# A change to a kernel

A Trainium2 kernel in raw Bass. Each change is traced through the code before it is run; then its result is given, and at the end why.

## The inputs

From the reference program:

~~~python
kernel_name = 'mk_adaln_d2_jaxref_r8_ab4df4'
~~~

The reference program's inputs, by name, type and shape:

~~~text
L0_attn_x: float32 [4, 1024, 128]
L0_attn_Wi: float32 [512, 128]
L0_attn_conv_w: float32 [256, 1, 4]
L0_attn_conv_b: float32 [256]
L0_attn_Wx: float32 [96, 256]
L0_attn_Wdt: float32 [256, 64]
L0_attn_bdt: float32 [256]
L0_attn_A_log: float32 [256, 16]
L0_attn_Dp: float32 [256]
L0_attn_Wo: float32 [128, 256]
L0_ffn_router_w: float32 [8, 128]
L0_ffn_w_gate: float32 [8, 256, 128]
L0_ffn_w_up: float32 [8, 256, 128]
L0_ffn_w_down: float32 [8, 128, 256]
L0_c: float32 [4, 128]
L0_wmod: float32 [128, 768]
L1_attn_W_in: float32 [128, 772]
L1_attn_conv_w: float32 [512, 4]
L1_attn_conv_b: float32 [512]
L1_attn_dt_bias: float32 [4]
L1_attn_A_log: float32 [4]
L1_attn_D: float32 [4]
L1_attn_rms_w: float32 [256]
L1_attn_W_out: float32 [256, 128]
L1_attn_ln_g: float32 [128]
L1_attn_ln_b: float32 [128]
L1_ffn_gate_w: float32 [8, 128]
L1_ffn_gate_b: float32 [8]
L1_ffn_expert_bias: float32 [8]
L1_ffn_w1: float32 [8, 128, 512]
L1_ffn_b1: float32 [8, 512]
L1_ffn_w2: float32 [8, 512, 128]
L1_ffn_b2: float32 [8, 128]
L1_c: float32 [4, 128]
L1_wmod: float32 [128, 768]
~~~

## The kernel

This version passes the check below. Parts that the changes do not touch are left out, as marked.

~~~python
from contextlib import ExitStack
import concourse.bass as bass
from concourse import mybir
ALU = mybir.AluOpType
ACT = mybir.ActivationFunctionType
F32 = mybir.dt.float32
BF16 = mybir.dt.bfloat16
F16 = mybir.dt.float16
AX = mybir.AxisListType.X
P = 128
NBATCH = 4
SEQ = 1024
TOKENS = NBATCH * SEQ
TILES = TOKENS // P
BT = SEQ // P
COL = 512
NCOL = SEQ // COL
TAPS = 4
PAD = TAPS - 1
EPS = 1e-5
JITTER = 0.01
D_IN = 256
HALVES = D_IN // P
N0 = 16
RANK = 64
F0 = 256
NE = 8
# ... lines 28 to 38 left out
               "fetched3 fetched4 fetched5 fetched6 fetched7 stored0 stored1")
ROUTE_SEMS = "step chosen_done counted marked taken split spot_step"
# ... lines 41 to 47 stand in the diff
    pool_products = [0]
    for g in range(TOTAL):
        vector_products.append(vector_products[-1] + (0 if on_pool(g) else 2))
        pool_products.append(pool_products[-1] + (1 if on_pool(g) else 0))
# ... lines 52 to 58 stand in the diff
    kept_by_pool = lambda g: half_of(g) == 0 and on_pool(g)
    kept_by_act = lambda g: half_of(g) == 0 and not on_pool(g)
# ... lines 61 to 63 left out
        pool_kept.append(pool_kept[-1] + (1 if kept_by_pool(g) else 0))
    FIRST_LOW, FIRST_V, FIRST_SOFT, FIRST_SUM, FIRST_U = 1, 2, 5, 7, 8
# ... lines 66 to 72 stand in the diff
    TAPPED = SCALED + TAPS
# ... lines 74 to 83 stand in the diff
            if s == FIRST_LOW:
                out += [("low", 0, 1)]
            if FIRST_V <= s < FIRST_V + HALVES:
                out += [("v", 0, HALVES + s - FIRST_V)]
            for n in FIRST_TURN:
                if FIRST_TURN[n] <= s < FIRST_TURN[n] + 2:
# ... lines 90 to 114 left out
    read = lambda *key: place[key] + 1
    with ExitStack() as ctx:
        sb = lambda name, shape, dt=F32: ctx.enter_context(nc.sbuf_tensor("ma_" + name, shape, dt))
        sem = lambda name: m.kept.enter_context(nc.semaphore("ma_" + name))
        y_ps = ctx.enter_context(nc.psum_tensor("y_ps", [P, HALVES, COL], F32))
# ... lines 120 to 124 left out
        delta = [sb(f"delta{r}", [P, HALVES, SEQ]) for r in range(2)]
        u = [sb(f"u{r}", [P, HALVES, SEQ]) for r in range(2)]
        low = sb("low", [RANK + 2 * N0, SEQ])
        row_b = [sb(f"row_b{i}", [P, COL]) for i in range(BS)]
        row_c = [sb(f"row_c{i}", [P, COL]) for i in range(CS)]
        bu = [sb(f"bu{i}", [P, HALVES, COL]) for i in range(BUS)]
# ... lines 131 to 137 stand in the diff
        rows = [nc.dram_tensor(f"bc_rows{b}", (2 * N0, SEQ), F32).ap() for b in range(NBATCH)]
        first_x, mod_loaded, taps_loaded, x_loaded, rest_loaded = (
            sem(n) for n in "first_x mod_loaded taps_loaded x_loaded rest_loaded".split())
        mod_done, prep, act_prep, pool_prep, xn_done, rows_moved = (
            sem(n) for n in "mod_done prep act_prep pool_prep xn_done rows_moved".split())
        (piece_done, piece_read, silu_done, z_silu_done, soft_step, ln_done, delta_done, u_done, stored, bu_done,
         decay_done, scan_done, product_done, pool_product_done, acc_done, yg_done, out_done, x_done, wo_done,
         counted, chain, var_log, rstd_done, shift_done, hat_done, logits_done, logits_read, act_carry,
         pool_carry) = (
            sem(n) for n in ("piece_done piece_read silu_done z_silu_done soft_step ln_done delta_done u_done stored "
                             "bu_done decay_done scan_done product_done pool_product_done acc_done yg_done out_done "
                             "x_done wo_done counted chain var_log rstd_done shift_done hat_done logits_done "
                             "logits_read act_carry pool_carry").split())
        loaded_b = [sem(f"loaded_b{i}") for i in range(BS)]
        loaded_c = [sem(f"loaded_c{i}") for i in range(CS)]
        block = ctx.enter_context(nc.Block())
# ... lines 154 to 164 stand in the diff
        size = m.lnb_gate[0:NBATCH].rearrange("b (l g) d -> b l g d", l=2)
        xn = [h[0], h[HS - 1]]
# ... lines 167 to 178 left out
        def _(sp):
            def store(b):
                sp.wait_ge(piece_read, read("low", b, NCOL - 1))
                sp.dma_start(rows[b], low[RANK:RANK + 2 * N0, :]).then_inc(stored, 16)
            def store_half(c):
                sp.wait_ge(piece_read, read("low", 0, c))
# ... lines 185 to 203 left out
            def store_rows(b):
                sp.wait_ge(piece_read, read("back", b, 1))
                sp.dma_start(m.xs[0][b * SEQ:(b + 1) * SEQ, :].rearrange("(t p) d -> p t d", p=P), hat[:]
                             ).then_inc(m.rows_stored, 16)
# ... lines 208 to 217 left out
            def load(dst, src, s):
                sp.dma_start(dst, src).then_inc(s, 16)
# ... lines 220 to 231 left out
            load(dp0[:], a["dp0"], taps_loaded)
            for b in range(1, NBATCH):
                load_x(b, range(BT), x_loaded)
            load(m.wz0[:], a["L0_WiT"][:, D_IN:2 * D_IN], rest_loaded)
            load(m.wo0[:], a["L0_WoT"].rearrange("(j p) n -> p j n", p=P), rest_loaded)
            load(wmod[1], a["L1_wmod"], rest_loaded)
# ... lines 238 to 246 stand in the diff
            load(m.count[:], a["count"].partition_broadcast(P), rest_loaded)
            store_half(0)
# ... lines 249 to 267 left out
            for g in range(TOTAL):
# ... lines 269 to 279 left out
                if g == UNITS + 16:
# ... lines 281 to 293 stand in the diff
        def _(pe):
            def project(bank, weights, b, c, taps):
                for k in taps:
                    mm = pe.matmul(bank, weights(k), m.hT[:, b, c * COL + k:c * COL + k + COL],
                                   start=(k == taps[0]), stop=(k == taps[-1]))
                return mm
            def wait_x(b, c):
                if b + c == 0:
                    pe.wait_ge(piece_read, read("x", 0, 1))
                else:
                    pe.wait_ge(silu_done, 2 * b + c)
            def columns(bank, l):
# ... lines 306 to 354 left out
            def skip(b, c):
                if b + c > 0:
                    pe.wait_ge(yg_done, 2 * b + c)
                else:
                    pe.wait_ge(piece_read, read("mod", 0, 2))
                    pe.wait_ge(prep, DIAGONAL)
# ... lines 361 to 363 left out
            def add_state(g):
                if g % N0 == 0:
                    skip(g // UNITS, half_of(g))
                for j in range(HALVES):
# ... lines 368 to 371 left out
                    mm = pe.matmul(y_ps[:, j, :], m.ident[:], h[g % HS][:, j, :], start=False, stop=True,
                                   skip_group_check=True)
# ... lines 374 to 383 stand in the diff
                    pe.wait_ge(logits_read, b)
                for t in range(COL // P):
                    tok = slice(c * COL + t * P, c * COL + (t + 1) * P)
                    for j in range(HALVES):
                        mm = pe.matmul(piece[:, t * P:(t + 1) * P], sz[:, j, tok], wo[:, b, j, :], start=(j == 0),
                                       stop=(j == 1))
                mm.then_inc(out_done, 1)
            def logits(b):
                pe.wait_ge(piece_read, read("back", b, 1))
# ... lines 393 to 396 left out
            pe.wait_ge(prep, CLEARED + 1)
            for _ in range(WARM):
                pe.matmul(piece[:, 0:P], m.ones[:], m.ones[:], start=True, stop=True)
            pe.wait_ge(act_prep, SILU_C)
            pe.wait_ge(mod_loaded, 48)
            columns(y_ps[:, 1, :], 0).then_inc(mod_done, 1)
            for key in early_keys:
                bank, before = first_banks[key]
                if before is not None:
                    pe.wait_ge(piece_read, read(*before))
                if key == ("x", 0, 0):
                    pe.wait_ge(prep, CLEARED)
                    pe.wait_ge(prep, TAPPED)
                if key == ("turn", 1, 1):
                    pe.wait_ge(prep, SCALED)
                if key == ("low", 0, 0):
                    pe.wait_ge(taps_loaded, 16 * 8)
                if key == ("mod", 0, 0):
                    pe.wait_ge(rest_loaded, 16 * 13)
                make(key, bank)
            for b in range(NBATCH):
                for s in range(UNITS):
                    if s == OUT[0]:
# ... lines 420 to 422 left out
                    for key in pieces(b, s):
# ... lines 424 to 433 stand in the diff
            add_state(TOTAL - 2)
            add_state(TOTAL - 1)
            project_out(NBATCH - 1, 1)
        @block.scalar
        def _(act):
            def soften(b, c):
                r = b % 2
                act.wait_ge(piece_read, read("v", b, 2 * c + 1))
                act.activation(u[r][:, :, col(c)], u[r][:, :, col(c)], ACT.Exp, scale=-1.0).then_inc(soft_step, 1)
            def soften_log(b, c):
                r = b % 2
                act.wait_ge(soft_step, 2 * b + c + 1)
                act.activation(u[r][:, :, col(c)], u[r][:, :, col(c)], ACT.Ln, bias=1.0).then_inc(ln_done, 1)
            def read_piece(key):
                kind, b, i = key
                bank = bank_of(key)
                act.wait_ge(piece_done, place[key] + 1)
                if kind in ("turn", "hat"):
                    sub = int(kind == "hat")
                    ins = act.activation(m.hT[:, b, PAD + i * COL:PAD + (i + 1) * COL], bank, ACT.Identity,
                                         bias=m.shift[:, 0, sub, b:b + 1], scale=m.scale[:, 0, sub, b:b + 1])
                elif kind == "back":
                    ins = act.activation(hat[:, i * (BT // 2):(i + 1) * (BT // 2), :],
                                         bank.rearrange("p (t d) -> p t d", t=BT // 2), ACT.Copy)
                elif kind == "x":
                    j, c = halves[i]
                    if 2 * b + c >= XS:
                        act.wait_ge(u_done, 2 * b + c - XS + 1)
                    ins = act.activation(xp(b, c)[:, j, :], bank, ACT.Identity if b + c > 0 else ACT.Silu,
                                         bias=m.cb0[:, j:j + 1])
                elif kind == "z":
                    j, c = halves[i]
                    ins = act.activation(sz[:, j, col(c)], bank, ACT.Copy)
                elif kind == "low":
                    if b > 0:
                        act.wait_ge(stored, 16 * (b + 1))
                    ins = act.activation(low[:, col(i)], bank[0:RANK + 2 * N0, :], ACT.Copy)
                elif kind == "v":
# ... lines 472 to 478 stand in the diff
                    ins = act.activation(u[r][:, j, col(c)], bank, ACT.Abs, bias=m.bdt0[:, j:j + 1])
                elif kind == "columns":
                    columns = bank[:, 0:4 * NBATCH].rearrange("p (g j b) -> p g j b", g=2, j=2)
                    act.activation(m.shift[:, 1], columns[:, :, 0, :], ACT.Copy)
# ... lines 483 to 494 stand in the diff
                s = 2 * g + j
                if n == 0 and j == 0:
                    act.wait_ge(delta_done, 2 * b + c + 1)
                if s == 0:
                    act.wait_ge(pool_prep, 1)
                if s < DS:
                    act.wait_ge(piece_read, read(*last_use[s]))
                else:
                    before, side = (s - DS) // 2, (s - DS) % 2
                    if on_pool(before):
                        act.wait_ge(scan_done, s - DS + 1)
# ... lines 506 to 567 left out
            act.wait_ge(piece_read, read("x", 0, 3))
            xs = xp(0, 1)
            act.activation(xs[:], xs[:], ACT.Silu).then_inc(silu_done, 1)
            act.preload_act_table_set("natural_log_exp_and_others")
            for b in range(NBATCH):
# ... lines 573 to 578 stand in the diff
                        root(b - 1)
                    if b > 0 and HAT <= s < HAT + BT // 2:
                        make_hat(b - 1, 2 * (s - HAT))
                        make_hat(b - 1, 2 * (s - HAT) + 1)
# ... lines 583 to 591 left out
                    if more and s == X_SILU:
                        act.wait_ge(piece_read, read("x", b + 1, 3))
# ... lines 594 to 597 left out
                    if s == Z_SILU:
                        act.wait_ge(piece_read, read("z", b, 3))
                        for c in range(NCOL):
                            z = sz[:, :, col(c)]
# ... lines 602 to 608 stand in the diff
                    if b == 0 and s == FIRST_SOFT + 1:
                        soften_log(0, 1)
# ... lines 611 to 616 left out
        def _(pool):
            def make_u(b, c):
                r = b % 2
                pool.wait_ge(delta_done, 2 * b + c + 1)
                pool.tensor_tensor(u[r][:, :, col(c)], delta[r][:, :, col(c)], xp(b, c)[:], ALU.mult).then_inc(u_done, 1)
            def make_bu(g):
                b, c = g // UNITS, half_of(g)
                pool.wait_ge(loaded_b[g % BS], 16 * (g // BS + 1))
                pool.wait_ge(u_done, 2 * b + c + 1)
                if g >= BUS:
                    pool.wait_ge(scan_done, 2 * (g - BUS) + 2)
                pool.tensor_tensor(bu[g % BUS][:], u[b % 2][:, :, col(c)], both(row_b[g % BS]), ALU.mult).then_inc(bu_done, 1)
            def times_c(g):
# ... lines 630 to 636 left out
                pool.tensor_tensor(hs[:], hs[:], both(row_c[g % CS]), ALU.mult).then_inc(pool_product_done, 1)
# ... lines 638 to 653 left out
                pool.wait_ge(chain, before + 7)
                pool.tensor_scalar(var[:], var[:], 0.25, EPS, ALU.mult, ALU.add).then_inc(chain, 1)
# ... lines 656 to 675 stand in the diff
                make_bu(g)
            for g in range(TOTAL):
# ... lines 678 to 685 stand in the diff
                    make_bu(g + LEAD)
# ... lines 687 to 695 stand in the diff
        @block.vector
        def _(dve):
            def scan(g, j):
# ... lines 699 to 703 left out
                if on_pool(g) and g >= HS:
                    dve.wait_ge(acc_done, g - HS + 1)
# ... lines 706 to 724 left out
            def gate(b, c):
# ... lines 726 to 737 left out
            def count(t):
                dve.wait_ge(x_done, t // (COL // P) + 1)
                dve.bn_stats(m.stats[:, t, :], m.X[:, t, :]).then_inc(counted, 1)
            def read_logits(b):
                dve.wait_ge(logits_done, b + 1)
                dve.tensor_copy(m.logits[0][:, b * BT * NE:(b + 1) * BT * NE], piece[:, 0:BT * NE]).then_inc(logits_read, 1)
            preps = [CLEARED]
            def then_prep(ins):
                preps[0] += 1
                ins.then_inc(prep, 1)
            def settle():
                dve.wait_ge(prep, preps[0])
            def first_moments(tiles):
# ... lines 751 to 762 left out
                then_prep(dve.scalar_tensor_tensor(v, v, 1.0 / P, d, ALU.mult, ALU.add))
            def normalize(b, t):
                tile = b * BT + t
                dve.tensor_scalar(xn[b][:, t, :], m.X[:, tile, :], mean0[:, tile:tile + 1], rstd0[:, tile:tile + 1],
                                  ALU.subtract, ALU.mult).then_inc(xn_done, 1)
# ... lines 768 to 778 stand in the diff
                elif i == 3:
                    then_prep(dve.tensor_scalar(gates, gates, 0.0, 2.0, ALU.is_ge, ALU.mult))
# ... lines 781 to 794 stand in the diff
            first_moments(slice(0, BT))
            dve.wait_ge(mod_done, 1)
            columns = y_ps[:, 1, 0:4 * NBATCH].rearrange("p (g j b) -> p g j b", g=2, j=2)
            then_prep(dve.tensor_copy(m.shift[:, 0], columns[:, :, 0, :]))
            then_prep(dve.tensor_scalar(m.scale[:, 0], columns[:, :, 1, :], 1.0, None, ALU.add))
            dve.wait_ge(act_prep, FIRST_ROOT)
# ... lines 801 to 812 left out
            dve.wait_ge(act_prep, OTHER_ROOT)
# ... lines 814 to 818 left out
            dve.tensor_tensor(u[0][:, :, col(0)], delta[0][:, :, col(0)], xp(0, 0)[:], ALU.mult).then_inc(u_done, 1)
            for b in range(NBATCH):
                more = b + 1 < NBATCH
                for s in range(UNITS):
# ... lines 823 to 829 left out
                    for c in range(NCOL):
                        of = b - c
                        if of >= 0:
                            if s == GATE[c]:
                                gate(of, c)
                            if s == OUT[c] + 1:
# ... lines 836 to 854 stand in the diff
def route(nc, a, m, layer):
    choices = CHOICES[layer]
    slots = SLOTS[layer]
    tag = f"r{layer}_"
    LAST = NBATCH - 1
# ... lines 860 to 864 left out
    with ExitStack() as ctx:
        sb = lambda name, shape, dt=F32: ctx.enter_context(nc.sbuf_tensor(tag + name, shape, dt))
        sem = lambda name: m.kept.enter_context(nc.semaphore(tag + name))
# ... lines 868 to 891 left out
        done, marks, act_marks = layer + 1, *m.marks_before
        m.marks_before = (marks + own_marks(groups), act_marks + 2 * len(by_act))
# ... lines 894 to 899 stand in the diff
            moment_step, root_step, hat_done, act_hat_done, turned, written, lg_done, back_done, back_read = (
                sem(n) for n in "moment_step root_step hat_done act_hat_done turned written lg_done back_done "
                "back_read".split())
        block = ctx.enter_context(nc.Block())
        @block.tensor
        def _(pe):
            if layer == 0:
                for r in range(2):
                    pe.wait_ge(hat_done if r else act_hat_done, HALF)
                    for t in range(HALF):
                        tr = pe.transpose(hat_ps[r][:, t * P:(t + 1) * P], hat[:, r * HALF + t, :], m.ident[:])
                    tr.then_inc(turned, 1)
                for r in range(2):
                    pe.wait_ge(written, r + 1)
                    for t in range(r * HALF, (r + 1) * HALF):
                        mm = pe.matmul(lg_ps[:, t * NE:(t + 1) * NE], m.hT[:, LAST, PAD + t * P:PAD + (t + 1) * P],
                                       m.router[:], start=True, stop=True)
                mm.then_inc(lg_done, 1)
                for r in range(2):
                    for t in range(r * HALF, (r + 1) * HALF):
                        tr = pe.transpose(hat_ps[r][:, t % HALF * P:(t % HALF + 1) * P],
                                          m.hT[:, LAST, PAD + t * P:PAD + (t + 1) * P], m.ident[:])
                    tr.then_inc(back_done, 1)
            pe.wait_ge(chosen_done, done)
            flat = chosen[:].rearrange("p t e -> p (t e)")
            pe.matmul(ahead_ps[:], m.beforeb[:], flat, start=True, stop=True)
            pe.matmul(total_ps[:], m.onesb[:], flat, start=True, stop=True).then_inc(counted, 1)
            for k in range(choices):
                for t in range(TILES):
                    if t % MARK == 0:
                        g = (k * TILES + t) // MARK
                        pe.wait_ge(marked, marks + own_marks(g + 1))
                        if g in by_act:
                            pe.wait_ge(spot_step, act_marks + 2 * by_act.index(g) + 2)
                    mm = pe.matmul(take_ps[:], at_spot[:, k, t, :], in_slot[:, k, t, :], start=(k + t == 0),
                                   stop=(k == choices - 1 and t == TILES - 1))
            mm.then_inc(taken, 1)
        @block.scalar
        def _(act):
            if layer == 0:
                act.wait_ge(moment_step, 1)
                act.activation(var[:], var[:], ACT.Ln).then_inc(root_step, 1)
                act.wait_ge(root_step, 1)
                act.activation(var[:], var[:], ACT.Exp, scale=-0.5).then_inc(root_step, 1)
                act.wait_ge(moment_step, 2)
                for t in range(HALF):
                    act.activation(hat[:, t, :], m.X[:, LAST * BT + t, :], ACT.Identity, bias=tmp[:, t:t + 1],
                                   scale=var[:, t:t + 1]).then_inc(act_hat_done, 1)
                for r in range(2):
                    act.wait_ge(turned, r + 1)
                    act.activation(m.hT[:, LAST, PAD + r * COL:PAD + (r + 1) * COL], hat_ps[r][:], ACT.Identity,
                                   bias=m.shift[:, 0, 1, LAST:], scale=m.scale[:, 0, 1, LAST:]).then_inc(written, 1)
                for r in range(2):
                    act.wait_ge(back_done, r + 1)
                    act.activation(hat[:, r * HALF:(r + 1) * HALF, :], hat_ps[r][:].rearrange("p (t d) -> p t d", t=HALF),
                                   ACT.Copy).then_inc(back_read, 1)
            act.wait_ge(split, done)
            for i, g in enumerate(by_act):
                k, t0 = divmod(g * MARK, TILES)
                for t in range(t0, t0 + MARK):
                    near = act.activation(at_spot[:, k, t, :], m.counth[:], ACT.Abs, bias=spot_below[:, k, t:t + 1])
                near.then_inc(spot_step, 1)
                act.wait_ge(spot_step, act_marks + 2 * i + 1)
                group = at_spot[:, k, t0:t0 + MARK, :]
                act.activation(group, group, ACT.Relu, scale=-1.0, bias=1.0).then_inc(spot_step, 1)
        @block.vector
        def _(dve):
# ... lines 967 to 991 left out
            def first_of_max(scores, k, T):
                every = [P, T.stop - T.start, NE]
# ... lines 994 to 1043 left out
            for k in range(choices):
                for g in range(TILES // MARK):
# ... lines 1046 to 1049 left out
                    dve.tensor_tensor(in_slot[:, k, T, :], m.counth[:, 0:slots].unsqueeze(1).broadcast_to(B),
                                      slot[:, k, T].unsqueeze(2).broadcast_to(B), ALU.is_equal).then_inc(marked, 1)
                    if of not in by_act:
                        dve.tensor_tensor(at_spot[:, k, T, :], m.counth[:].unsqueeze(1).broadcast_to(A),
                                          spot[:, k, T].unsqueeze(2).broadcast_to(A), ALU.is_equal).then_inc(marked, 1)
# ... lines 1055 to 1058 left out
            then(dve.tensor_tensor(past_tile[:], m.count[0:1, 0:slots].unsqueeze(2).broadcast_to(S),
                                   upto_e[0:1, :].unsqueeze(1).broadcast_to(S), ALU.is_ge))
            then(dve.tensor_reduce(owner[:], past_tile[:], AX, ALU.add))
            then(dve.tensor_scalar(owner[:], owner[:], float(NE - 1), None, ALU.min))
# ... lines 1063 to 1071 stand in the diff
                sp.wait_ge(back_read, 2)
                sp.dma_start(m.xs[0][LAST * SEQ:, :].rearrange("(t p) d -> p t d", p=P), hat[:]).then_inc(m.rows_stored, 16)
                sp.wait_ge(m.rows_stored, 16 * NBATCH)
            else:
                own = WIDTH[1] - P
                sp.dma_start(m.w[1][:, :, 0:own], a["experts1"]).then_inc(m.late, 16)
                sp.dma_start(m.w[1][:, :, own:], a["L1_ffn_b2"].partition_broadcast(P)).then_inc(m.late, 16)
            sp.wait_ge(m.late, LATE[layer])
def sorted_experts(nc, m, layer):
# ... lines 1081 to 1084 left out
    GROUP, READ = 4, 8
    ROWS, AHEAD, WS, HS = 8, 4, 7, 3
    tag = f"s{layer}_"
    with ExitStack() as ctx:
        sb = lambda name, shape, dt=F32: ctx.enter_context(nc.sbuf_tensor(tag + name, shape, dt))
        sem = lambda name: m.sems["so_" + name]
# ... lines 1091 to 1103 left out
        block = ctx.enter_context(nc.Block())
        @block.gpsimd
        def _(pool):
            pool.wait_ge(m.rows_stored, 16 * NBATCH * (layer + 1))
            for s in range(slots):
                if s >= AHEAD:
                    pool.wait_ge(turned, base + s - AHEAD + 1)
                pool.indirect_dma_start(rows[s % ROWS][:], None, m.xs[layer], bass.IndirectOffsetOnAxis(
                    ap=m.take[:, s:s + 1], axis=0)).then_inc(fetched[s % ROWS], 16)
        @block.tensor
        def _(pe):
            def turn(s):
                pe.wait_ge(fetched[s % ROWS], 16 * ((base + s) // ROWS + 1))
                if s >= 2:
                    pe.wait_ge(turn_read, base + s - 1)
                pe.transpose(xt_ps[s % 2][:, 0:P], rows[s % ROWS][:], m.ident[:]).then_inc(turned, 1)
            def widen(s):
                pe.wait_ge(copied, base + s + 1)
                pe.wait_ge(turn_read, base + s + 1)
                if s >= 2:
                    pe.wait_ge(ht_done, base + s - 1)
                for f in range(UP // P):
                    mm = pe.matmul(up_ps[s % 2][:, f * P:(f + 1) * P], w[s % WS][:, f * P:(f + 1) * P], xt[s % 2][:],
                                   start=True, stop=True)
                mm.then_inc(up_done, 1)
            def narrow(s):
                pe.wait_ge(ht_done, base + s + 1)
                if s >= 2:
                    pe.wait_ge(out_read, base + s - 1)
                for f in range(FB):
                    mm = pe.matmul(out_ps[s % 2][:, 0:P], ht[s % HS][:, f * P:(f + 1) * P],
                                   w[s % WS][:, UP + f * P:UP + (f + 1) * P], start=(f == 0), stop=(f == FB - 1))
                mm.then_inc(out_done, 1)
            for i in range(slots + 3):
                if i < slots:
                    turn(i)
                if 1 <= i < slots + 1:
                    widen(i - 1)
                if i >= 3:
                    narrow(i - 3)
        @block.scalar
        def _(act):
            def read_turned(s):
                act.wait_ge(turned, base + s + 1)
                if s >= 2:
                    act.wait_ge(up_done, base + s - 1)
                act.activation(xt[s % 2][:], xt_ps[s % 2][:, 0:P], ACT.Copy).then_inc(turn_read, 1)
            def activate(s):
                act.wait_ge(up_done, base + s + 1)
                if layer == 0:
                    if s >= 2:
                        act.wait_ge(ht_done, base + s - 1)
                    act.activation(act_g[s % 2][:], up_ps[s % 2][:, 0:F0], ACT.Silu).then_inc(act_done, 1)
                else:
                    if s >= HS:
                        act.wait_ge(out_done, base + s - HS + 1)
                    for f in range(FB):
                        ins = act.activation(ht[s % HS][:, f * P:(f + 1) * P], up_ps[s % 2][:, f * P:(f + 1) * P],
                                             ACT.Relu, bias=w[s % WS][:, 2 * F1 + f:2 * F1 + f + 1])
                    ins.then_inc(ht_done, 1)
            for i in range(slots + 1):
                if i < slots:
                    read_turned(i)
                if i >= 1:
                    activate(i - 1)
        @block.vector
        def _(dve):
# ... lines 1171 to 1207 left out
        def _(sp):
            for g in range(slots // GROUP):
                sp.wait_ge(out_read, base + (g + 1) * GROUP)
                sp.dma_start(m.ys[layer][g * GROUP * P:(g + 1) * GROUP * P, :].rearrange("(q p) d -> p q d", p=P),
                             outs[g % 2][:]).then_inc(stored[g % 2], 16)
            for r in range(2):
                sp.wait_ge(stored[r], 16 * ((base + slots) // (2 * GROUP)))
def combine(nc, m):
    GROUP = 4
    GROUPS = TILES // GROUP
    BUFFERS = 4
    with ExitStack() as ctx:
        sb = lambda name, shape, dt=F32: ctx.enter_context(nc.sbuf_tensor("c1_" + name, shape, dt))
        sem = lambda name: m.kept.enter_context(nc.semaphore("c1_" + name))
        y = [sb(f"y{i}", [P, GROUP, P]) for i in range(BUFFERS)]
        fetched, before = m.rows_fetched, m.fetches
        x_done, stored = sem("x_done"), sem("stored")
        block = ctx.enter_context(nc.Block())
        @block.gpsimd
        def _(pool):
            for g in range(GROUPS):
                if g >= BUFFERS:
                    pool.wait_ge(x_done, 2 * (g - BUFFERS + 1))
                for t in range(g * GROUP, (g + 1) * GROUP):
                    pool.indirect_dma_start(y[g % BUFFERS][:, t % GROUP, :], None, m.ys[1], bass.IndirectOffsetOnAxis(
                        ap=m.where[:, 0, t:t + 1], axis=0)).then_inc(fetched[g % BUFFERS], 16)
        @block.vector
        def _(dve):
            for g in range(GROUPS):
                dve.wait_ge(fetched[g % BUFFERS], before + 16 * GROUP * (g // BUFFERS + 1))
                ys = y[g % BUFFERS]
                tiles = slice(g * GROUP, (g + 1) * GROUP)
                dve.tensor_tensor(ys[:], ys[:], m.gate[:, 1, 1, g // 2, :].unsqueeze(1).broadcast_to([P, GROUP, P]),
                                  ALU.mult).then_inc(x_done, 1)
                dve.wait_ge(x_done, 2 * g + 1)
                dve.tensor_tensor(m.X[:, tiles, :], m.X[:, tiles, :], ys[:], ALU.add).then_inc(x_done, 1)
        @block.sync
        def _(sp):
            for g in range(GROUPS):
                sp.wait_ge(x_done, 2 * g + 2)
                sp.dma_start(m.out[g // 2, g % 2 * COL:(g % 2 + 1) * COL, :].rearrange("(t p) d -> p t d", p=P),
                             m.X[:, g * GROUP:(g + 1) * GROUP, :]).then_inc(stored, 16)
            sp.wait_ge(stored, 16 * GROUPS)
def middle(nc, m):
    ROUNDS = range(NBATCH + 2)
    UPDATES = BT - 1
    GROUP, GROUPS, FETCH = 4, 2, 4
# ... lines 1255 to 1258 left out
    CS, AHEAD = 3, 4
# ... lines 1260 to 1298 left out
    read = lambda *key: place[key] + 1
# ... lines 1300 to 1304 left out
    with ExitStack() as ctx:
        sb = lambda name, shape, dt=F32: ctx.enter_context(nc.sbuf_tensor("mi_" + name, shape, dt))
        two = lambda name, shape: [sb(f"{name}{i}", shape) for i in range(2)]
        sem = lambda name: m.kept.enter_context(nc.semaphore("mi_" + name))
# ... lines 1309 to 1330 left out
        rows = [nc.dram_tensor(f"cs_rows{b}", (BT * HEADS, P), F32).ap() for b in range(NBATCH)]
# ... lines 1332 to 1354 left out
        block = ctx.enter_context(nc.Block())
# ... lines 1356 to 1358 left out
        four = lambda t: t.unsqueeze(1).broadcast_to(H4)
        spread = lambda v: v.unsqueeze(2).broadcast_to([P, HEADS, HD])
        flat = lambda t: t[:].rearrange("p h d -> p (h d)")
# ... lines 1362 to 1366 left out
        def _(sp):
            def store_rows(n):
                sp.wait_ge(row_read, n + 1)
                sp.dma_start(rows[n], row_sb[:]).then_inc(row_stored, 16)
# ... lines 1371 to 1401 left out
        def _(pool):
# ... lines 1403 to 1451 left out
        def _(pe):
            def piece(key):
                i = place[key]
                bank = pre[i % 2]
# ... lines 1456 to 1484 left out
            def sums(n):
                pe.wait_ge(dA_done, n + 1)
                every = dA[n % 2][:].rearrange("p t h -> p (t h)")
# ... lines 1488 to 1598 left out
        def _(act):
            def read_piece(key):
                i = place[key]
                bank = pre[i % 2]
                kind, n = key[:2]
                act.wait_ge(piece_done, i + 1)
                if kind in ("n10", "n11"):
                    sub, r = int(kind == "n11"), key[2]
                    ins = act.activation(m.hT[:, n, PAD + r * COL:PAD + (r + 1) * COL], bank[:], ACT.Identity,
                                         bias=m.shift[:, 1, sub, n:n + 1], scale=m.scale[:, 1, sub, n:n + 1])
                elif kind in ("back10", "back11"):
                    first = n * BT + key[2] * GROUP
                    ins = act.activation(m.rows[:, first:first + GROUP, :], bank[:].rearrange("p (t d) -> p t d", t=GROUP),
# ... lines 1612 to 1904 left out
            def read_logits(n):
                dve.wait_ge(lg_done, n + 1)
                dve.tensor_copy(m.logits[1][:, n * BT * NE:(n + 1) * BT * NE], lg_ps).then_inc(lg_read, 1)
# ... lines 1908 to 2010 left out
def build(nc, a, out):
    with ExitStack() as ctx:
        sb = lambda name, shape, dt=F32: ctx.enter_context(nc.sbuf_tensor(name, shape, dt))
# ... lines 2014 to 2020 left out
        m.count = sb("count", [P, P])
# ... lines 2022 to 2031 left out
        m.count128 = sb("count128", [P, TILES])
# ... lines 2033 to 2038 left out
        m.gate = sb("gate", [P, 2, 2, NBATCH, P])
        m.wc1 = sb("wc1", [P, TAPS, D_IN])
        m.win1 = sb("win1", [P, COL])
# ... lines 2042 to 2046 left out
        m.negA1 = sb("negA1", [P, HEADS])
        m.d1 = sb("d1", [P, HALVES])
        m.wout1 = sb("wout1", [P, HALVES, P])
# ... lines 2050 to 2052 left out
        m.gb1 = sb("gb1", [P, 2, NE])
# ... lines 2054 to 2071 left out
        m.wo0 = sb0("wo0", [P, HALVES, P])
        m.router = sb0("router", [P, NE])
        m.sems = {}
        for name in SORTED_SEMS.split():
            m.sems["so_" + name] = ctx.enter_context(nc.semaphore("so_" + name))
        for name in ROUTE_SEMS.split():
            m.sems["ro_" + name] = ctx.enter_context(nc.semaphore("ro_" + name))
# ... lines 2079 to 2104 left out
        gate, up, down = (np.asarray(inputs["L0_ffn_w_" + n]).transpose(0, 2, 1) for n in ("gate", "up", "down"))
# ... lines 2106 to 2146 left out
~~~

## The check

Each version is built for the chip and then run in the instruction-level simulator with its race detector on. The run must end, and the outputs must be finite and agree with the reference within bounds. A version can fail by a data race, a semaphore race, a deadlock, NaN or inf, wrong values, a read of memory that it has not written, or a refusal by the build. The simulator fills memory that was never written with NaN and refuses most reads of bytes that still belong to an earlier tile.

## Change 1, to the kernel above

~~~diff
--- before.py
+++ after.py
@@ -41,7 +41,7 @@
 def mamba(nc, a, m):
     UNITS = 2 * N0
     TOTAL = NBATCH * UNITS
-    BS, CS, BUS, HS, DS, XS = 4, 5, 5, 6, 5, 3
+    BS, CS, BUS, HS, DS, XS = 4, 5, 7, 6, 5, 3
     LEAD = 3
     on_pool = lambda g: g % UNITS % 3 == 2
     vector_products = [0]
@@ -52,7 +52,9 @@
     Z, XP = (5, 6, 8, 11), (4, 7, 10, 13)
     Z_SILU, X_SILU, LOW, V, SOFT, SUM, U = 12, 14, 16, 18, 23, 25, 27
     GATE, OUT, COUNT = (18, 1), (22, 2), (24, 5)
-    MOMENTS, ROOT, SHIFT, HAT, TURN, BACK, LOGITS = 14, 15, 16, 25, (27, 29), (28, 30), 31
+    USUAL = 14, 15, 16, 25, (27, 29), (28, 30), 31
+    AHEAD_OF_OUT = 10, 11, 12, 13, (15, 17), (16, 18), 20
+    norm_units = lambda b: AHEAD_OF_OUT if b == NBATCH - 1 else USUAL
     CHAIN = 8
     halves = [(j, c) for c in range(NCOL) for j in range(HALVES)]
     half_of = lambda g: g % UNITS // N0
@@ -66,7 +68,7 @@
     WARM = 14
     FIRST_HAT = {2: 9, 3: 17}
     FIRST_TURN = {2: 14, 3: 24}
-    ROWS, STORE_ROWS, LOAD_ROWS, WEIGH_OUT, FIRST_MOD, LAYER1 = 3, 11, 13, 18, 12, 4
+    ROWS, STORE_ROWS, LOAD_ROWS, WEIGH_OUT, FIRST_MOD, LAYER1 = 3, 11, 13, 18, 12, 8
     BLOCKS = 12
     CLEARED, FIRST_MOMENTS = 1, 2 + BT + 6
     SCALED = FIRST_MOMENTS + 2
@@ -74,10 +76,11 @@
     DIAGONAL = TAPPED + HALVES
     OTHER_MOMENTS = DIAGONAL + TILES - BT + 6
     SHIFTED = OTHER_MOMENTS + 1
-    MODULATED = SHIFTED + 7
+    MODULATED = SHIFTED + 6
     SILU_C, FIRST_ROOT, DECAY0, OTHER_ROOT, DECAY1 = 1, 3, 4, 6, 7
     def pieces(b, s):
         out = []
+        TURN, BACK = norm_units(b)[4:6]
         if b == 0:
             if s == FIRST_MOD:
                 out += [("columns", 0, 0)]
@@ -131,7 +134,7 @@
         h = [sb(f"h{i}", [P, HALVES, COL]) for i in range(HS)]
         carry = sb("carry", [P, HALVES, N0])
         cT, scT = sb("cT", [P, 2, NBATCH]), sb("scT", [P, 2, NBATCH])
-        dp0, rms = sb("dp0", [P, HALVES]), sb("rms", [P, HALVES])
+        dp0 = sb("dp0", [P, HALVES])
         wo = sb("wo", [P, NBATCH, HALVES, P])
         hat = sb("hat", [P, BT, P])
         mean, var, shift = (sb(n, [P, BT]) for n in ("mean", "var", "shift"))
@@ -154,11 +157,9 @@
         col = lambda c: slice(c * COL, (c + 1) * COL)
         both = lambda row: row[:].unsqueeze(1).broadcast_to([P, HALVES, COL])
         flat = lambda t: t[:].rearrange("p j t -> p (j t)")
-        cw0, cw1 = (flat(delta[1])[:, i * TAPS * D_IN:(i + 1) * TAPS * D_IN].rearrange("p (k d) -> p k d", k=TAPS)
-                    for i in range(2))
+        cw0 = flat(delta[1])[:, 0:TAPS * D_IN].rearrange("p (k d) -> p k d", k=TAPS)
         wmod = [flat(u[1])[:, l * 6 * P:(l + 1) * 6 * P] for l in range(2)]
-        win0, wout_raw = (flat(u[1])[:, 12 * P + i * D_IN:12 * P + (i + 1) * D_IN] for i in range(2))
-        wout_raw = wout_raw.rearrange("p (j n) -> p j n", j=HALVES)
+        win0 = flat(u[1])[:, 12 * P:12 * P + D_IN]
         modulation = m.gate[0:NBATCH].rearrange("b l g n d -> b (l g n) d")[:, 0:BLOCKS + 2, :]
         by_layer = modulation[:, 0:BLOCKS, :].rearrange("b (l j) d -> b l j d", l=2)
         ln_rows = m.lng_gate[0:NBATCH, 0:2, :]
@@ -238,9 +239,6 @@
             load(ln_rows[:, 0, :], a["L1_attn_ln_g"].partition_broadcast(NBATCH), rest_loaded)
             load(ln_rows[:, 1, :], a["L1_attn_ln_b"].partition_broadcast(NBATCH), rest_loaded)
             load(m.win1[:], a["L1_attn_W_in"][:, D_IN:D_IN + COL], rest_loaded)
-            load(cw1, a["L1_conv_row"][:, 0:D_IN].partition_broadcast(P), rest_loaded)
-            load(wout_raw, a["L1_attn_W_out"].rearrange("(j p) n -> p j n", p=P), rest_loaded)
-            load(rms[:], a["rms"], rest_loaded)
             load(m.negA1[:], a["L1_attn_A_log"].partition_broadcast(P), rest_loaded)
             load(m.gb1[:, 0, :], a["L1_ffn_gate_b"].partition_broadcast(P), rest_loaded)
             load(m.gb1[:, 1, :], a["L1_ffn_expert_bias"].partition_broadcast(P), rest_loaded)
@@ -281,13 +279,14 @@
                     load_vectors()
                 if s == 4 and b >= 2:
                     store_rows(b - 2)
+                if s == 22 and b == NBATCH - 1:
+                    store_rows(b - 1)
                 if s == 22 and b + 1 < NBATCH:
                     store(b + 1)
                 if g + 2 < TOTAL:
                     load_b(g + 2)
                 if g > 0:
                     load_c(g)
-            store_rows(NBATCH - 2)
             sp.wait_ge(m.rows_stored, 16 * (NBATCH - 1))
             sp.wait_ge(m.later_loaded, 16 * 13)
         @block.tensor
@@ -374,10 +373,14 @@
                 mm.then_inc(acc_done, 1)
             def project_out(b, c):
                 if b + c == 0:
-                    pe.wait_ge(wo_done, NBATCH)
+                    pe.wait_ge(wo_done, 1)
                 pe.wait_ge(yg_done, 2 * b + c + 1)
                 if c == 0:
                     pe.wait_ge(piece_read, placed[b, OUT[0]])
+                    if b == NBATCH - 1:
+                        pe.wait_ge(logits_read, b)
+                elif b == NBATCH - 1:
+                    pe.wait_ge(x_done, 2 * b + 1)
                 elif b == 0:
                     pe.wait_ge(piece_read, placed[1, OUT[1]])
                 else:
@@ -424,10 +427,10 @@
                         pe.wait_ge(piece_read, place[key])
                         if b > 0 and s == (XP[0] if b + 1 < NBATCH else Z[0]):
                             pe.wait_ge(x_done, 2 * (b - 1) + 2)
-                        if s in (FIRST_TURN[3], TURN[0]):
+                        if s in (FIRST_TURN[3], USUAL[4][0]):
                             pe.wait_ge(x_done, 2 * b + 1)
                         make(key, piece[:])
-                    if b > 0 and s == LOGITS:
+                    if b > 0 and s == norm_units(b)[6]:
                         logits(b - 1)
                     if b * UNITS + s >= 2:
                         add_state(b * UNITS + s - 2)
@@ -472,7 +475,8 @@
                     j, c = halves[i]
                     r = b % 2
                     if b == 1:
-                        act.wait_ge(pool_prep, 10)
+                        act.wait_ge(prep, TAPPED)
+                        act.wait_ge(piece_read, read("columns", 0, 0))
                     if b > 1:
                         act.wait_ge(bu_done, (b - 1) * UNITS)
                     act.activation(delta[r][:, j, col(c)], bank, ACT.Relu, bias=m.bdt0[:, j:j + 1])
@@ -483,12 +487,15 @@
                     ins = act.activation(m.scale[:, 1], columns[:, :, 1, :], ACT.Identity, bias=1.0)
                 elif i == 1:
                     two = bank[0:NBATCH, :].rearrange("b (l n d) -> b l n d", l=2, n=2)
-                    act.activation(modulation[:, 4:6, :], two[:, 0], ACT.Copy)
-                    ins = act.activation(modulation[:, 10:12, :], two[:, 1], ACT.Copy)
+                    for l in range(2):
+                        act.activation(modulation[:, 6 * l + 4, :], two[:, l, 0], ACT.Identity, bias=1.0)
+                        ins = act.activation(modulation[:, 6 * l + 5, :], two[:, l, 1], ACT.Copy)
                 else:
                     l = i // 2
-                    ins = act.activation(modulation[:, 6 * l:6 * l + 4, :],
-                                         bank[0:NBATCH, :].rearrange("b (n d) -> b n d", n=4), ACT.Copy)
+                    four = bank[0:NBATCH, :].rearrange("b (n d) -> b n d", n=4)
+                    act.activation(modulation[:, 6 * l, :], four[:, 0], ACT.Copy)
+                    act.activation(modulation[:, 6 * l + 1, :], four[:, 1], ACT.Identity, bias=1.0)
+                    ins = act.activation(modulation[:, 6 * l + 2:6 * l + 4, :], four[:, 2:4], ACT.Copy)
                 ins.then_inc(piece_read, 1)
             def state_decay(g, j):
                 b, c, n = g // UNITS, half_of(g), g % N0
@@ -573,6 +580,7 @@
                 more = b + 1 < NBATCH
                 for s in range(UNITS):
                     g = b * UNITS + s
+                    ROOT, HAT = norm_units(b)[1], norm_units(b)[3]
                     if 1 < g + 1 < TOTAL:
                         state_decay(g + 1, 0)
                     if b > 0 and s == ROOT:
@@ -602,7 +610,7 @@
                             act.activation(z, z, ACT.Silu).then_inc(z_silu_done, 1)
                         act.preload_act_table_set("natural_log_exp_and_others")
                     if b == 0 and s == ROWS:
-                        act.wait_ge(rest_loaded, 16 * 13)
+                        act.wait_ge(rest_loaded, 16 * 10)
                         act.activation(m.negA1[:], m.negA1[:], ACT.Exp).then_inc(act_prep, 1)
                     if b == 0 and s == FIRST_SOFT:
                         soften(0, 1)
@@ -656,20 +664,12 @@
             def make_shift(b):
                 pool.wait_ge(rstd_done, b + 1)
                 pool.tensor_tensor(shift[:], mean[:], var[:], ALU.mult).then_inc(shift_done, 1)
-            def prepare_layer1(i):
-                if i == 0:
-                    pool.wait_ge(rest_loaded, 16 * 13)
-                if i < TAPS:
-                    pool.tensor_tensor(m.wc1[:, i, :], m.win1[:, 0:D_IN], cw1[:, i, :], ALU.mult).then_inc(pool_prep, 1)
-                elif i < TAPS + HALVES:
-                    j = i - TAPS
-                    pool.tensor_scalar(m.wout1[:, j, :], wout_raw[:, j, :], rms[:, j:j + 1], None, ALU.mult
-                                       ).then_inc(pool_prep, 1)
-                else:
-                    pool.tensor_scalar(m.count128[:], m.count[:, 0:TILES], float(P), None, ALU.mult).then_inc(pool_prep, 1)
-                    pool.tensor_tensor(m.gb1[:, 0, :], m.gb1[:, 0, :], m.gb1[:, 1, :], ALU.add).then_inc(pool_prep, 1)
-                    pool.wait_ge(act_prep, DECAY1)
-                    pool.tensor_scalar(m.negA1[:], m.negA1[:], -1.0, None, ALU.mult).then_inc(pool_prep, 1)
+            def prepare_small():
+                pool.wait_ge(rest_loaded, 16 * 10)
+                pool.tensor_scalar(m.count128[:], m.count[:, 0:TILES], float(P), None, ALU.mult).then_inc(pool_prep, 1)
+                pool.tensor_tensor(m.gb1[:, 0, :], m.gb1[:, 0, :], m.gb1[:, 1, :], ALU.add).then_inc(pool_prep, 1)
+                pool.wait_ge(act_prep, DECAY1)
+                pool.tensor_scalar(m.negA1[:], m.negA1[:], -1.0, None, ALU.mult).then_inc(pool_prep, 1)
             pool.wait_ge(act_prep, DECAY0)
             pool.tensor_scalar(m.negA0[:], m.negA0[:], -1.0, None, ALU.mult).then_inc(pool_prep, 1)
             for g in range(LEAD):
@@ -678,8 +678,8 @@
                 b, s = g // UNITS, g % UNITS
                 if g == FIRST_U:
                     make_u(0, 1)
-                if b == 0 and LAYER1 <= s < LAYER1 + TAPS + HALVES + 1:
-                    prepare_layer1(s - LAYER1)
+                if b == 0 and s == LAYER1:
+                    prepare_small()
                 if b + 1 < NBATCH and U <= s < U + 2:
                     make_u(b + 1, s - U)
                 if g + LEAD < TOTAL:
@@ -687,9 +687,9 @@
                 if g > 0 and on_pool(g - 1):
                     times_c(g - 1)
                 if b > 0:
-                    if s == MOMENTS:
+                    if s == norm_units(b)[0]:
                         moments(b - 1)
-                    if s == SHIFT:
+                    if s == norm_units(b)[2]:
                         make_shift(b - 1)
             if on_pool(TOTAL - 1):
                 times_c(TOTAL - 1)
@@ -768,11 +768,8 @@
             def modulate_rows(i):
                 gates = by_layer[:, :, 2:6:3, :]
                 settle()
-                if i == 0:
+                if i == 1:
                     dve.wait_ge(piece_read, read("mod", 0, 2))
-                    scales = by_layer[:, :, 1:6:3, :]
-                    then_prep(dve.tensor_scalar(scales, scales, 1.0, None, ALU.add))
-                elif i == 1:
                     then_prep(dve.tensor_scalar(size, gates, -1.0, 0.25, ALU.mult, ALU.max))
                 elif i == 2:
                     then_prep(dve.scalar_tensor_tensor(size, gates, 1.0, size, ALU.mult, ALU.max))
@@ -781,14 +778,15 @@
                 elif i == 4:
                     then_prep(dve.scalar_tensor_tensor(gates, gates, -1.0, size, ALU.add, ALU.mult))
                 else:
-                    dve.wait_ge(rest_loaded, 16 * 13)
+                    dve.wait_ge(rest_loaded, 16 * 10)
                     for k in range(2):
                         then_prep(dve.tensor_tensor(modulation[:, BLOCKS + k, :], by_layer[:, 1, 2, :], ln_rows[:, k, :],
                                                     ALU.mult))
-            def weigh_out(b):
+            def weigh_out():
+                every = [P, NBATCH, HALVES, P]
                 dve.wait_ge(rows_moved, 16 * 2)
-                dve.tensor_tensor(wo[:, b], m.wo0[:], m.gate[:, 0, 0, b, :].unsqueeze(1).broadcast_to([P, HALVES, P]),
-                                  ALU.mult).then_inc(wo_done, 1)
+                dve.tensor_tensor(wo[:], m.wo0[:].unsqueeze(1).broadcast_to(every),
+                                  m.gate[:, 0, 0].unsqueeze(2).broadcast_to(every), ALU.mult).then_inc(wo_done, 1)
             dve.memset(m.hT[:, :, 0:PAD], 0.0).then_inc(prep, 1)
             then_prep(dve.memset(m.ones[:], 1.0))
             dve.wait_ge(first_x, 32)
@@ -836,19 +834,20 @@
                                 add_out(of, c)
                             if COUNT[c] <= s < COUNT[c] + COL // P:
                                 count(of * BT + c * (COL // P) + s - COUNT[c])
-                    if b == 0 and ROWS <= s < ROWS + 6:
+                    if b == 0 and ROWS < s < ROWS + 6:
                         modulate_rows(s - ROWS)
                     if b == 0 and s == FIRST_SUM:
                         make_delta(0, 1)
-                    if b == 0 and WEIGH_OUT <= s < WEIGH_OUT + NBATCH:
-                        weigh_out(s - WEIGH_OUT)
+                    if b == 0 and s == WEIGH_OUT:
+                        weigh_out()
                     if b > 1 and s == 1:
                         read_logits(b - 2)
+                    if b == NBATCH - 1 and s == norm_units(b)[6] + 1:
+                        read_logits(b - 1)
                     if more and SUM <= s < SUM + 2:
                         make_delta(b + 1, s - SUM)
             times_c(TOTAL - 1, 1)
             gate(NBATCH - 1, 1)
-            read_logits(NBATCH - 2)
             add_out(NBATCH - 1, 1)
             for t in range(TILES - COL // P, TILES):
                 count(t)
@@ -894,6 +893,8 @@
         if layer == 0:
             hat = sb("hat", [P, BT, P])
             ex = sb("ex", R)
+            cw1, wout_raw, rms = sb("cw1", [P, TAPS, D_IN]), sb("wout_raw", [P, HALVES, P]), sb("rms", [P, HALVES])
+            raw_loaded = sem("raw_loaded")
             mean, var, tmp = (sb(n, [P, BT]) for n in ("mean", "var", "tmp"))
             hat_ps = [ctx.enter_context(nc.psum_tensor(f"{tag}hat_ps{i}", [P, COL], F32)) for i in range(2)]
             lg_ps = ctx.enter_context(nc.psum_tensor(tag + "lg_ps", [P, BT * NE], F32))
@@ -1063,9 +1064,20 @@
             then(dve.tensor_copy(m.owner[:, 0:slots], owner[:]))
             dve.wait_ge(taken, done)
             then(dve.tensor_scalar(m.take[:, 0:slots], take_ps[:], float(TOKENS // 2), None, ALU.add))
+        if layer == 0:
+            @block.gpsimd
+            def _(pool):
+                pool.wait_ge(raw_loaded, 16 * 3)
+                for k in range(TAPS):
+                    pool.tensor_tensor(m.wc1[:, k, :], m.win1[:, 0:D_IN], cw1[:, k, :], ALU.mult)
+                for j in range(HALVES):
+                    pool.tensor_scalar(m.wout1[:, j, :], wout_raw[:, j, :], rms[:, j:j + 1], None, ALU.mult)
         @block.sync
         def _(sp):
             if layer == 0:
+                sp.dma_start(cw1[:], a["L1_conv_row"][:, 0:D_IN].partition_broadcast(P)).then_inc(raw_loaded, 16)
+                sp.dma_start(wout_raw[:], a["L1_attn_W_out"].rearrange("(j p) n -> p j n", p=P)).then_inc(raw_loaded, 16)
+                sp.dma_start(rms[:], a["rms"]).then_inc(raw_loaded, 16)
                 sp.dma_start(m.w[0][:], a["experts0"]).then_inc(m.late, 16)
                 for dst, block in ((m.gate[:, 0, 1], 5), (m.gate[:, 1, 1], 11), (m.lng_gate[:], 12), (m.lnb_gate[:], 13)):
                     sp.dma_start(dst, m.mod_rows[:, block, :].partition_broadcast(P)).then_inc(m.late, 16)
~~~

### Trace

1. The diff, hunk by hunk.
 - `BUS` goes 5 to 7, so there are two more `bu` buffers.
 - `norm_units(b)` gives an earlier schedule for the last batch; `LAYER1` goes 4 to 8.
 - `MODULATED` goes from SHIFTED + 7 to + 6.
 - mamba's `rms`, `cw1` and `wout_raw` are removed, with three loads on `rest_loaded`.
 - `store_rows(NBATCH - 2)` moves to s == 22 of the last batch.
 - `project_out` waits change: `wo_done` 1, plus `logits_read` or `x_done` in the last batch.
 - The turn guard becomes `USUAL[4][0]`; the logits unit becomes `norm_units(b)[6]`.
 - Act's b == 1 write of `delta[1]` waits on `prep` and on the columns read instead of `pool_prep`.
 - The mod pieces add 1.0 on act; `modulate_rows(0)` disappears.
 - Act, pool and vector waits on `rest_loaded` go from 16 * 13 to 16 * 10.
 - `prepare_layer1` shrinks to `prepare_small`; `weigh_out` becomes one instruction; `read_logits` moves.
 - route gains `cw1`, `wout_raw`, `rms`, `raw_loaded`, a gpsimd block and three loads.

2. Space. Each `bu` is HALVES * COL * 4 = 4096 bytes per partition, so mamba grows by 8192 less 8 for `rms`. route grows by 4096 + 1024 + 8 bytes. Neither total can be formed because allocation lines are left out; no printed line shows an overflow.

3. `MODULATED`. Old `modulate_rows` made 1 `then_prep` for each of i = 0 to 4 and 2 for i = 5, seven in all. The new one runs with s = 4 to 8, so i = 1 to 5: 1+1+1+1+2 = 6. This matches SHIFTED + 6. i = 1 takes over the wait on `read("mod", 0, 2)`.

4. Scale offsets on act. The old vector code added 1 to `by_layer[:, :, 1:6:3, :]`, columns 1 and 4 of each layer. With l = i // 2, act now adds 1 to `modulation[:, 6 * l + 1]` from the four-wide pieces, and to 6 * l + 4 from piece i == 1. Columns 0, 2 to 3 and 5 are copied. All six blocks of both layers are written once; bias 1.0 is already used with Identity in `m.scale[:, 1]`. The values match.

5. `weigh_out`. `m.gate[:, 0, 0]` is [P, 4, 128], and unsqueeze(2) makes [P, 4, 1, 128]. `m.wo0` unsqueezed at 1 is [P, 1, 2, 128]. Both broadcast to [128, 4, 2, 128], the shape of `wo`. One increment meets `wait_ge(wo_done, 1)`. Closed.

6. Does the new guard on `delta[1]` cover its old contents? Only `cw0` remains there, and its reader is the tap preparation that `prep` counts to TAPPED. `cw1` no longer lives there, so no pool read remains. The columns read covers a PE use completed before `piece_read`. That closes the overlap as far as the printed lines go.

7. `rest_loaded`, counted. Before: `wz0`, `wo0`, `wmod[1]`, two `ln_rows`, `win1`, `cw1`, `wout_raw`, `rms`, `negA1`, two `gb1`, `count`. That is 13 loads, 208 in value, and every printed wait was 16 * 13. After: 13 - 3 = 10 loads, each `.then_inc(s, 16)`, so the final value is 160. The Trainium skill says in its DMA page that a DMA adds 16 on completion, so nothing here yields more.

8. Which waits on `rest_loaded` remain, and were all lowered? Act at s == ROWS: now 16 * 10. Pool in `prepare_small`: 16 * 10. Vector in `modulate_rows(5)`: 16 * 10. One more is printed on the tensor engine, in the loop over `early_keys`: `if key == ("mod", 0, 0): pe.wait_ge(rest_loaded, 16 * 13)`. The tensor hunks start at 374 and 424 and do not reach it. It still asks for 208.

9. Is that branch reached? The definition of `early_keys` is left out, so the test is indirect. In the main loop `add_state(0)` is called at s = 2, where `b * UNITS + s >= 2`. It calls `skip(0, 0)`, which runs `pe.wait_ge(piece_read, read("mod", 0, 2))`. The PE itself makes that piece, so in the passing version it must already be issued at s ≤ 2. The printed b == 0 part of `pieces` places "columns" at FIRST_MOD = 12, "low" at 1, "v" from 5 and turns at 14 and 24, and no "mod". The early loop names `("mod", 0, 0)`, and the wait there is the one before `make` on that key. So `("mod", 0, 0)` is an early key and the PE executes the wait.

10. Could unseen loads supply the missing 48? The unseen sync lines are unchanged. Had they added loads on `rest_loaded`, the passing code's waits at 13 would have been below the total, and the new waits at 10 would be too. The thirteen printed loads equal the old constant exactly, and the diff removes exactly three. The value stops at 160, below 208.

11. Following the stall. The PE stops before `make(("mod", 0, 0))`. Act waits in `read_piece` on `piece_done` for the mod pieces; vector waits in `modulate_rows(1)` on `piece_read`; `add_state(0)` is never issued, so `acc_done` never advances and the state buffers `h` are not released. Sync's later loads depend on those engines. No other instruction increments `rest_loaded`. The block cannot end.

12. Remaining places, briefly. route's gpsimd block waits `raw_loaded` 16 * 3 for three loads, each writing its own tensor; `m.win1` was loaded in mamba, whose pool waited for all 10 `rest_loaded` loads. The operands are SBUF only, legal for GpSimd. Its outputs carry no increment; their reader is `middle`, in a later block. In the last batch `read_logits(2)` comes at s = 21, after logits at s = 20, before `project_out(3, 0)` at s = 22, which waits `logits_read` 3. `project_out(3, 1)` waits `x_done` 7, met by `add_out(3, 0)` at s = 23. `store_rows(2)` at s = 22 waits for the read of the "back" pieces, which the PE makes at s = 16 and 18. None of these fails earlier than step 8.

13. Weighing. The PE wait at 208 on a semaphore that ends at 160 holds on every schedule and comes in mamba's opening part, before the moved tail of the last batch and before route. The forecast is a hang; the remaining doubts are the unseen `early_keys` and the unsummed SBUF space.

Verdict before the run: it deadlocks (chance of passing: 4 in 100).

### Result

The version deadlocked.

~~~text
DeadlockException: Deadlock detected!
simulate(): machine quiescent with 36 timeline(s) still parked — deadlock:
  core 0 I-1813: parked on SemWait { wait: SyncWait { sync_type: semaphore, id: 139, ant_name: Some("ma_piece_done"), wait_mode: sem_ge_imm, wait_value: Some(12), wait_reg: None }, receive_overhead_ns: 8 }
  core 0 I-2840: parked on SemWait { wait: SyncWait { sync_type: semaphore, id: 150, ant_name: Some("ma_scan_done"), wait_mode: sem_ge_imm, wait_value: Some(6), wait_reg: None }, receive_overhead_ns: 35 }
[cut]
~~~

## Trying a fix

Step 8 found this fault. The message has one waiter at `ma_piece_done` 12 and one at `ma_scan_done` 6, and is then cut. Piece 12 is likely `("mod", 0, 0)`, held by the PE's `pe.wait_ge(rest_loaded, 16 * 13)` against a final 160; the scans likely starve behind it.

~~~diff
--- before.py
+++ after.py
@@ -416,5 +416,5 @@
                     pe.wait_ge(taps_loaded, 16 * 8)
                 if key == ("mod", 0, 0):
-                    pe.wait_ge(rest_loaded, 16 * 13)
+                    pe.wait_ge(rest_loaded, 16 * 10)
                 make(key, bank)
             for b in range(NBATCH):
~~~

Ten loads on `rest_loaded` give 160, so the PE's wait can now pass, and at 160 all ten have landed, those that the mod pieces read included. The patch adds no memory and moves no other count. The risk is a fault hidden behind the hang: the last batch's earlier hat and turns, the seven `bu` buffers, or a left-out wait on an old count. The printed counts agree, which favours a pass. Chance of passing: 86 in 100.

The patched version passed the check.

The pass confirms that the wait for 208 was the fault and that no second one hid behind it in the simulator; the patched version was not run on a chip. It does not show whose wait `ma_scan_done` 6 was, nor that piece 12 is the mod piece; the lines that would settle either are left out. The patch cures the fault and gives up nothing, since it still waits for all ten loads.

## Why change 1 failed

A wait must not exceed the increments that can reach it. The rule comes from the code; the Trainium skill's DMA page adds that the full 16 of each DMA marks its data as landed. Before the change thirteen loads met `16 * 13` exactly. A chip would hang as well, because nothing else printed increments the semaphore; that was not run.

The trace in hindsight. The forecast of a hang was right; steps 7 and 8 decided it. One detail of step 9 is false: it puts "v" from 5, but the code has `FIRST_V` = 2 (5 is `FIRST_SOFT`); the inference that the mod piece is an early key does not rest on it. Step 11's place for vector is likely wrong too: `ma_scan_done` still below 6 means that the scan of g = 2 had not finished, so vector likely stands before unit 4, where `modulate_rows(1)` is called.

Step 9 inferred that `("mod", 0, 0)` is an early key, since `early_keys` is left out; that the one-line patch turned the hang into a pass settles it. The space doubt of step 2 is settled as well: the patched version was built and passed. Step 6 rested on left-out readers of `cw0`, step 11 on left-out sync lines ("Sync's later loads depend on those engines"), and step 12 on left-out parts of `pieces` and of `add_out`.

To carry over. When a change adds or removes loads, or other increments, of one counting semaphore, recount the increments and compare the total with every wait on that semaphore on every engine, including waits in lines the diff does not touch.
